# A change to a kernel

A Trainium2 kernel in raw Bass. Each change is traced through the code before it is run; then its result is given, and at the end why.

## The inputs

From the reference program:

~~~python
kernel_name = 'mk_vit_tower_d4_tok_img256_r4_e3ad93'
~~~

The reference program's inputs, by name, type and shape:

~~~text
x: float32 [4, 64, 64, 64]
L0_tok_norm_w: float32 [64]
L0_tok_norm_b: float32 [64]
L0_tok_fc_w: float32 [1, 64]
L0_tok_fc_b: float32 [1]
L0_attn_W_fx: float32 [512, 64]
L0_attn_b_fx: float32 [512]
L0_attn_W_x: float32 [512, 64]
L0_attn_b_x: float32 [512]
L0_attn_W_slice: float32 [64, 64]
L0_attn_b_slice: float32 [64]
L0_attn_temperature: float32 [1, 8, 1, 1]
L0_attn_hy_in_w: float32 [1168, 512]
L0_attn_hy_conv_w: float32 [640, 3]
L0_attn_hy_conv_b: float32 [640]
L0_attn_hy_dt_bias: float32 [8]
L0_attn_hy_A_log: float32 [8]
L0_attn_hy_D: float32 [8]
L0_attn_hy_fcD_w: float32 [8, 512]
L0_attn_hy_norm_w: float32 [512]
L0_attn_hy_out_w: float32 [512, 512]
L0_attn_out_w: float32 [64, 512]
L0_attn_out_b: float32 [64]
L0_ffn_Wr: float32 [64, 8]
L0_ffn_br: float32 [8]
L0_ffn_W1: float32 [8, 64, 128]
L0_ffn_b1: float32 [8, 128]
L0_ffn_W2: float32 [8, 128, 64]
L0_ffn_b2: float32 [8, 64]
L0_ffn_gamma: float32 [64]
L0_ffn_beta: float32 [64]
L1_attn_ln_w: float32 [2, 64]
L1_attn_ln_b: float32 [2, 64]
L1_attn_in_w: float32 [2, 256, 64]
L1_attn_out_w: float32 [2, 64, 128]
L1_attn_conv_w_f: float32 [2, 128, 4]
L1_attn_conv_b_f: float32 [2, 128]
L1_attn_xproj_w_f: float32 [2, 48, 128]
L1_attn_dt_w_f: float32 [2, 128, 16]
L1_attn_dt_b_f: float32 [2, 128]
L1_attn_A_log_f: float32 [2, 128, 16]
L1_attn_Dp_f: float32 [2, 128]
L1_attn_conv_w_r: float32 [2, 128, 4]
L1_attn_conv_b_r: float32 [2, 128]
L1_attn_xproj_w_r: float32 [2, 48, 128]
L1_attn_dt_w_r: float32 [2, 128, 16]
L1_attn_dt_b_r: float32 [2, 128]
L1_attn_A_log_r: float32 [2, 128, 16]
L1_attn_Dp_r: float32 [2, 128]
L1_attn_normf_w: float32 [64]
L1_attn_normf_b: float32 [64]
L1_ffn_attention_mask: float32 [8, 1, 1, 1024]
L1_ffn_wr: float32 [64, 1]
L1_ffn_br: float32 [1]
L1_ffn_w1: float32 [64, 256]
L1_ffn_b1: float32 [256]
L1_ffn_w2: float32 [256, 64]
L1_ffn_b2: float32 [64]
L2_attn_A: float32 [64]
L2_attn_Bv: float32 [64]
L2_attn_C: float32 [64, 48]
L2_attn_M: float32 [48, 8, 1]
L2_attn_M_phi_plus: float32 [24, 64, 64]
L2_attn_M_phi_minus: float32 [24, 64, 64]
L2_ffn_router_w1: float32 [64, 32]
L2_ffn_router_b1: float32 [32]
L2_ffn_router_w2: float32 [32, 6]
L2_ffn_router_b2: float32 [6]
L2_ffn_expert_w1: float32 [6, 64, 64]
L2_ffn_expert_b1: float32 [6, 64]
L2_ffn_expert_w2: float32 [6, 64, 64]
L2_ffn_expert_b2: float32 [6, 64]
L2_ffn_expert_w3: float32 [6, 64, 64]
L2_ffn_expert_b3: float32 [6, 64]
L3_attn_A_diag: float32 [64]
L3_attn_B: float32 [64, 64, 2]
L3_attn_C: float32 [64, 64, 2]
L3_attn_D: float32 [64]
L3_attn_dt: float32 [64]
L3_ffn_Wq_pk: float32 [64, 512]
L3_ffn_pk_keys: float32 [2, 64, 8, 32]
L3_ffn_Wq: float32 [64, 512]
L3_ffn_keys_table: float32 [32768, 64]
L3_ffn_values_table: float32 [32768, 64]
L3_ffn_Wo: float32 [512, 64]
~~~

## The kernel

This version passes the check below. Parts that the changes do not touch are left out, as marked.

~~~python
from contextlib import ExitStack
import numpy as np
import concourse.bass as bass
from concourse import mybir
ALU = mybir.AluOpType
ACT = mybir.ActivationFunctionType
F32 = mybir.dt.float32
I32 = mybir.dt.int32
U32 = mybir.dt.uint32
AX = mybir.AxisListType.X
P = 128
B, D, SEQ = 4, 64, 2048
TOK = B * SEQ
NT = TOK // P
TPB = SEQ // P
CH = 512
# ... lines 17 to 19 left out
class Scope:
# ... lines 21 to 26 left out
    def __exit__(self, *e):
        done = self.ctx.__exit__(*e)
        if self.sems and e[0] is None:
# ... lines 30 to 35 left out
    def sb(self, name, shape, dt=F32):
        return self.ctx.enter_context(self.nc.sbuf_tensor(f"{self.name}_{name}", list(shape), dt))
    def ps(self, name, shape, dt=F32):
        return self.ctx.enter_context(self.nc.psum_tensor(f"{self.name}_{name}", list(shape), dt))
    def sem(self, name, pool_dma=False):
        self.sems.append(self.ctx.enter_context(self.nc.semaphore(f"{self.name}_{name}")))
        if pool_dma:
            self.pool_sems.append(self.sems[-1])
        return self.sems[-1]
# ... lines 45 to 48 left out
def norm_turn(nc, name, h, hn, ident, hT=None, ln=None):
    with Scope(nc, name) as s:
# ... lines 51 to 54 left out
        normed, turns, copied = s.sem("normed"), s.sem("turns"), s.sem("copied")
# ... lines 56 to 83 left out
        def _(act):
# ... lines 85 to 93 left out
            if hT is not None:
                for c in range(NC):
                    act.wait_ge(turns, c + 1)
                    act.activation(hT[0:D, c * CH:(c + 1) * CH], turned[c % 2][:].rearrange("d a p -> d (a p)"),
                                   ACT.Copy).then_inc(copied, 1)
        if hT is not None:
            @block.tensor
            def _(pe):
                for c in range(NC):
# ... lines 103 to 107 left out
                    last.then_inc(turns, 1)
# ... lines 109 to 112 left out
def pack_cols(spec):
    at, n = {}, 0
    for name, rows, cols in spec:
        at[name] = (rows, n, cols)
# ... lines 117 to 121 left out
def select_top(nc, name, score, keep, k, ones, upper, rank=None):
    cols = score.shape[2]
    with Scope(nc, name) as s:
        trial, key, sign, took = (s.sb(n, [P, B], I32) for n in ("trial", "key", "sign", "took"))
        at = s.sb("at", [P, B, cols])
# ... lines 127 to 146 left out
        def _(dve):
            done = [0]
            def count_where(op, values):
# ... lines 150 to 152 left out
                dve.tensor_reduce(count[:], at[:], AX, ALU.add).then_inc(counted, 1)
# ... lines 154 to 227 left out
def image_scores(nc, A, xt, score, ident):
    rows = A["l0_rows"]
    with Scope(nc, "l0i") as s:
# ... lines 231 to 235 left out
        loaded, turns = s.sem("loaded"), s.sem("turns")
# ... lines 237 to 241 left out
        def _(sp):
            sp.dma_start(par[:], rows.broadcast_to((P, 3 * D + 1))).then_inc(loaded, 16)
            for b in range(B):
                if b >= 2:
                    sp.wait_ge(turns, G * (b - 1))
                sp.dma_start(img[:, b % 2, :], A["l0_x"][b]).then_inc(imaged[b % 2], 16)
        @block.tensor
        def _(pe):
            for b in range(B):
                pe.wait_ge(imaged[b % 2], 16 * (b // 2 + 1))
                for g in range(G):
# ... lines 253 to 258 left out
                    last.then_inc(turns, 1)
        @block.scalar
        def _(act):
            for k in range(B * G):
                act.wait_ge(turns, k + 1)
                act.activation(xt[:, 8 * k:8 * k + 8, :], turned[k % 2][:], ACT.Copy).then_inc(copied, 1)
# ... lines 265 to 296 left out
HD, GS, HI = 8, 64, 512
NSTATE, HK = 64, 3
CJ = HI // P
CIN = 2 * HI + 2 * NSTATE + 2 * HD
BL = B * GS
# ... lines 302 to 310 left out
def slice_weights(nc, A, h, ident, ones, swT, raw):
    with Scope(nc, "pw") as s0:
# ... lines 313 to 344 left out
        with nc.Fori(0, B) as b:
            with Scope(nc, "pb") as u:
# ... lines 347 to 350 left out
                T = u.ps("T", [D, CH])
# ... lines 352 to 355 left out
                made, lowered, expd, ready = u.sem("made"), u.sem("lowered"), u.sem("expd"), u.sem("ready")
# ... lines 357 to 398 left out
                def _(act):
                    def fetch(c):
# ... lines 401 to 403 left out
                        act.activation(hTt[0:D, c % 2, :], T[:], ACT.Copy).then_inc(fetched, 1)
                    def keep(t):
                        act.wait_ge(flipped, t + 1)
                        act.activation(swT[:, b, :, t * P:(t + 1) * P], X2[t % 2][:], ACT.Copy).then_inc(kept, 1)
                    act.wait_ge(copied, 1)
                    fetch(0)
                    for t in range(TPB):
# ... lines 411 to 413 left out
                        act.activation(sw[:, t % 2], sw[:, t % 2], ACT.Exp).then_inc(expd, 1)
# ... lines 415 to 418 left out
                def _(dve):
# ... lines 420 to 427 left out
                    for t in range(TPB):
                        if t + 1 < TPB:
                            lower(t + 1)
                        dve.wait_ge(expd, t + 1)
# ... lines 432 to 445 left out
def mixer_inputs(nc, A, ident, raw, xcv, zs, dt_dram, dA_dram):
    with Scope(nc, "qi") as s0:
        uT = s0.sb("uT", [P, CJ, BL])
        with Scope(nc, "qa") as s:
# ... lines 450 to 454 left out
            loaded, flipped, copied, made, scaled = (s.sem(n) for n in ("loaded", "flipped", "copied", "made", "scaled"))
# ... lines 456 to 461 left out
            def _(pe):
# ... lines 463 to 467 left out
                for b in range(B):
                    pe.wait_ge(copied, b + 1)
                    if b >= 2:
                        pe.wait_ge(scaled, b - 1)
# ... lines 472 to 475 left out
                for b in range(B):
                    pe.wait_ge(scaled, b + 1)
# ... lines 478 to 482 left out
            def _(act):
                for b in range(B):
                    act.wait_ge(flipped, b + 1)
                    act.activation(rawT[:, b, :], R[0:D + 1, b, :], ACT.Copy).then_inc(copied, 1)
            @block.vector
            def _(dve):
                for b in range(B):
# ... lines 490 to 495 left out
                    dve.tensor_tensor(us[:, b, :].rearrange("g (h d) -> g h d", h=HD), U[b % 2][:, :, 0:D], bc(den[:], D),
                                      ALU.mult).then_inc(scaled, 1)
# ... lines 498 to 501 left out
        with Scope(nc, "qp") as s:
# ... lines 503 to 508 left out
            T = s.ps("T", [2 * HD, BL])
# ... lines 510 to 527 left out
            def _(pe):
# ... lines 529 to 532 left out
                for g, m in groups:
                    at = HI + (g * P if g <= CJ else HI + NSTATE)
# ... lines 535 to 544 left out
            def _(act):
                act.wait_ge(loaded, 48)
                act.wait_ge(made, 1)
                act.activation(dt[:], T[:], ACT.Identity, bias=dpar[:, 0:1]).then_inc(mag, 1)
                act.activation(e[:], T[:], ACT.Abs, bias=dpar[:, 0:1]).then_inc(mag, 1)
                act.wait_ge(mag, 2)
                act.activation(e[:], e[:], ACT.Exp, scale=-1.0).then_inc(mag, 1)
                act.wait_ge(mag, 3)
                act.activation(q[:], e[:], ACT.Ln, bias=1.0).then_inc(mag, 1)
                act.wait_ge(negd, 1)
                act.activation(dpar[:, 2:3], dpar[:, 1:2], ACT.Exp).then_inc(negd, 1)
                act.wait_ge(softd, 1)
                act.wait_ge(negd, 3)
                act.activation(dA[:], dt[:], ACT.Exp, scale=dpar[:, 2:3]).then_inc(mag, 1)
                act.wait_ge(zeroed, 1)
                act.wait_ge(made, 2)
                for g, m in groups:
                    act.activation(pad[0:m, g, :, HK - 1:], X[0:m, g, :].rearrange("p (b l) -> p b l", b=B),
                                   ACT.Copy).then_inc(copied, 1)
# ... lines 564 to 594 left out
def mixer_scan(nc, A, ident, xcv, zs, dt_dram, dA_dram, ow):
    with Scope(nc, "qs") as s:
# ... lines 597 to 610 left out
        crossed, mixed, mixer, squared = s.sem("crossed"), s.sem("mixed"), s.sem("mixer"), s.sem("squared")
# ... lines 612 to 616 left out
        def _(sp):
# ... lines 618 to 623 left out
            for b in range(B):
                if b >= 2:
                    sp.wait_ge(mixed, b - 1)
                sp.dma_start(dA[:, b % 2], dA_b[b:b + 1].broadcast_to((GS, 2 * HD, GS))).then_inc(decayed[b % 2], 16)
        @block.tensor
        def _(pe):
            pe.wait_ge(params, 80)
            for b in range(B):
# ... lines 632 to 641 left out
                pe.wait_ge(mixed, b + 1)
# ... lines 643 to 665 left out
        def _(act):
            for b in range(B):
# ... lines 668 to 670 left out
                act.activation(ygT[:, :, b * GS:(b + 1) * GS], G1[:], ACT.Copy).then_inc(copied, 1)
        @block.vector
        def _(dve):
            dve.tensor_copy(eye[:], bm(ident[0:GS, 0:GS], HD))
            dve.wait_ge(params, 80)
            for b in range(B):
# ... lines 677 to 702 left out
                dve.tensor_tensor(mt[:, :, 0:GS - 1], mt[:, :, 0:GS - 1], dec[:, 1, :, 1:GS], ALU.add).then_inc(mixed, 1)
# ... lines 704 to 759 left out
def l0_ffn(nc, A, h, ident, ones, upper, dram):
    with Scope(nc, "l0f") as s0:
# ... lines 762 to 771 left out
        with nc.Fori(0, B) as b:
            with Scope(nc, "l0b") as u:
# ... lines 774 to 779 left out
                T = [u.ps(f"T{i}", [P, 4, D]) for i in range(2)]
                placed = u.sem("placed")
                fetched, mixed, made, active = u.sem("fetched", pool_dma=True), u.sem("mixed"), u.sem("made"), u.sem("active")
# ... lines 783 to 785 left out
                def _(pool):
                    pool.wait_ge(placed, 1)
# ... lines 788 to 796 left out
                def _(pe):
# ... lines 798 to 811 left out
                    pe.wait_ge(mixed, 1)
# ... lines 813 to 825 left out
                def _(act):
                    def bias(c):
# ... lines 828 to 830 left out
                        act.activation(yT[:, c % 2, :], Y[c % 2][:], ACT.Identity, bias=b2s[:, 0:1]).then_inc(biased, 1)
                    act.wait_ge(fetched, 32 * K0)
                    act.wait_ge(mixed, 1)
                    for k in range(4 * K0):
# ... lines 835 to 837 left out
                        act.activation(hid[:, k % 2, :], X2[k % 2][:], ACT.Gelu,
                                       bias=w2[:, k % K0, D:D + 1]).then_inc(active, 1)
# ... lines 840 to 843 left out
                def _(dve):
                    dve.tensor_copy(at1[:], rows1[:, b])
                    dve.tensor_copy(at2[:], rows2[:, b]).then_inc(placed, 1)
# ... lines 847 to 852 left out
                    dve.tensor_tensor(w2m[:], w2[:, :, 0:D], bc(mw[:], D), ALU.mult).then_inc(mixed, 1)
# ... lines 854 to 863 left out
def route(nc, A, hT, ones, ident, chosen, rows1, rows2, par):
    with Scope(nc, "l0r") as s:
# ... lines 866 to 872 left out
        loaded, meaned, made, ready, expd = (s.sem(n) for n in ("loaded", "meaned", "made", "ready", "expd"))
# ... lines 874 to 898 left out
        def _(act):
            for i in range(2):
                act.wait_ge(ready, i + 1)
                act.activation(p[:], p[:], ACT.Exp, accum_out=red[:, 1:2]).then_inc(expd, 1)
            act.wait_ge(ready, 3)
            act.activation(sh[:, 1:2], sh[:, 1:2], ACT.Exp).then_inc(expd, 1)
        @block.vector
        def _(dve):
            def softmax(i):
# ... lines 908 to 911 left out
                dve.wait_ge(expd, i + 1)
# ... lines 913 to 917 left out
            dve.tensor_scalar(mean[:], mean[:], 1.0 / SEQ, None, ALU.mult).then_inc(meaned, 1)
# ... lines 919 to 938 left out
            dve.wait_ge(expd, 3)
# ... lines 940 to 951 left out
DI, DS, DR, DC, LAYERS = 2 * D, 16, 16, 4, 2
# ... lines 953 to 992 left out
def mamba_layer(nc, A, layer, hh, ident, sel, c_dram):
    PD = DC + 1 + 1 + 1 + DS
    with Scope(nc, f"m{layer}w") as s:
# ... lines 996 to 998 left out
        with Scope(nc, f"m{layer}p") as u:
# ... lines 1000 to 1012 left out
            def _(act):
                act.wait_ge(capped, 1)
                act.activation(negA[:], negA[:], ACT.Exp).then_inc(raised, 1)
# ... lines 1016 to 1020 left out
def mamba_batch(nc, layer, b, hh, ident, sel, inw, outw, par, negA, xpw, dtw, c_dram):
    hh_b = hh[:].rearrange("p (b t) d -> p b t d", b=B)
    pad = DC - 1
    with Scope(nc, f"m{layer}") as u:
# ... lines 1025 to 1053 left out
        def _(sp):
# ... lines 1055 to 1057 left out
            for k in range(2 * DS):
# ... lines 1059 to 1063 left out
                sp.dma_start(wide_c[:, k % CRING], c_dram[r, n:n + 1, :].broadcast_to((P, SEQ))).then_inc(c_in[k % CRING], 16)
        @block.gpsimd
        def _(pool):
            pool.memset(x[:, 0:pad], 0.0)
            pool.memset(x[:, pad + SEQ:], 0.0).then_inc(zeroed, 1)
# ... lines 1069 to 1138 left out
        def _(act):
            act.activation(turn_me, hh_b[:, b], ACT.Copy).then_inc(fetched, 1)
            for c in range(4):
                act.wait_ge(flipped, c + 1)
                act.activation(hT[:, ch(c)], W[0:D, 1, ch(c)], ACT.Copy).then_inc(turned, 1)
            act.wait_ge(zeroed, 1)
            for c in range(4):
                act.wait_ge(projected, c + 1)
                act.activation(x[:, pad + c * CH:pad + (c + 1) * CH], W[:, 0, ch(c)], ACT.Copy).then_inc(taken, 1)
            act.activation(gate[:], W[:, 1], ACT.Silu)
            for r in range(2):
                for c in range(4):
                    act.wait_ge(convd, 4 * r + c + 1)
                    act.activation(xc[:, r, ch(c)], work[r][:, ch(c)], ACT.Silu,
                                   bias=par[:, r, DC:DC + 1]).then_inc(silud, 1)
                for c in range(4):
                    act.wait_ge(listed, 4 * r + c + 1)
                    act.activation(listf[:, r, ch(c)], W[:, r, ch(c)], ACT.Copy)
                    act.activation(split[:, r, ch(c)], W[:, r, ch(c)], ACT.Copy).then_inc(rounded, 1)
                for c in range(4):
                    act.wait_ge(dtraw, 4 * r + c + 1)
                    act.activation(dt[:, r, ch(c)], W[:, r, ch(c)], ACT.Identity, bias=par[:, r, DC + 1:DC + 2])
                    act.activation(dtx[:, r, ch(c)], W[:, r, ch(c)], ACT.Abs,
                                   bias=par[:, r, DC + 1:DC + 2]).then_inc(mag, 1)
# ... lines 1163 to 1166 left out
                for c in range(4):
                    act.activation(dA[:, r, ch(c)], dtx[:, r, ch(c)], ACT.Ln, bias=1.0).then_inc(logd, 1)
                act.wait_ge(left, r + 1)
                act.activation(split[64:P, r], listf[64:P, r], ACT.Copy).then_inc(rounded2, 1)
            act.wait_ge(dtd, 8)
            for k in range(2 * DS):
# ... lines 1173 to 1175 left out
                act.activation(dA[:, k % 2], dt[:, r], ACT.Exp, scale=negA[:, r, n:n + 1]).then_inc(decayed, 1)
# ... lines 1177 to 1180 left out
        def _(dve):
            def conv(r):
                for c in range(4):
                    dve.wait_ge(taken, c + 1 if r == 0 else 4)
                    for i in range(DC):
                        at = (i if r == 0 else 2 * pad - i) + c * CH
# ... lines 1187 to 1236 left out
def l1_ffn(nc, A, h, ident, ones, upper, dram):
    keep_n = SEQ // 2 - 1
    with Scope(nc, "l1f") as s0:
# ... lines 1240 to 1263 left out
        with nc.Fori(0, B) as b:
            with Scope(nc, "l1b") as u:
# ... lines 1266 to 1298 left out
                def _(act):
                    for k in range(8):
# ... lines 1301 to 1303 left out
                        act.activation(hid[:, k // 2 % 2, k % 2, :], X2[k % 2][:], ACT.Gelu_apprx_tanh,
                                       bias=b1[:, k % 2:k % 2 + 1]).then_inc(active, 1)
# ... lines 1306 to 1316 left out
SK, ST, TAPS = 48, D, 8
# ... lines 1318 to 1322 left out
def l2_attn(nc, A, h, ident, dram):
    with Scope(nc, "l2a") as s0:
# ... lines 1325 to 1328 left out
        with Scope(nc, "l2m") as s:
# ... lines 1330 to 1332 left out
            loaded, scaled, made = s.sem("loaded"), s.sem("scaled"), s.sem("made")
# ... lines 1334 to 1342 left out
            def _(pe):
                pe.wait_ge(scaled, 1)
# ... lines 1345 to 1350 left out
            def _(dve):
# ... lines 1352 to 1359 left out
                dve.tensor_tensor(cb[:, 0, first:first + 1], cb[:, 0, first:first + 1], csum[:, 0:1],
                                  ALU.add).then_inc(scaled, 1)
# ... lines 1362 to 1371 left out
        with nc.Fori(0, B) as b:
            with Scope(nc, "l2r") as u:
# ... lines 1374 to 1378 left out
                T = u.ps("T", [P, TPB, D])
# ... lines 1380 to 1383 left out
                def _(sp):
# ... lines 1385 to 1387 left out
                    sp.dma_start(late[0:D, TAPS:TAPS + SEQ], hT_b[:, b, :]).then_inc(loaded, 16)
                    sp.dma_start(late[D:P, TAPS + 1:TAPS + SEQ], hT_b[:, b, 0:SEQ - 1]).then_inc(loaded, 16)
# ... lines 1390 to 1411 left out
                def _(pe):
                    pe.wait_ge(loaded, 64)
                    for q in range(TP):
                        for c in range(2):
                            at = TAPS + 1 - 2 * q + c * SEQ // 2
# ... lines 1417 to 1431 left out
def l2_ffn(nc, A, h, ident, dram):
    with Scope(nc, "l2f") as s0:
# ... lines 1434 to 1437 left out
        with nc.Fori(0, B) as b:
            with Scope(nc, "l2b") as u:
# ... lines 1440 to 1445 left out
                prob, top, idx = u.sb("prob", [P, TPB, 8]), u.sb("top", [P, TPB, 8]), u.sb("idx", [P, TPB, 8], U32)
# ... lines 1447 to 1457 left out
                ready, expd, iotad = u.sem("ready"), u.sem("expd"), u.sem("iotad")
# ... lines 1459 to 1504 left out
                def _(act):
                    act.activation(hT_c[:], hT_b[:, b], ACT.Copy).then_inc(fetched, 1)
                    act.wait_ge(loaded, 16 * 8)
                    for c in range(4):
                        act.wait_ge(routed, c + 1)
                        act.activation(rh[:, c * CH:(c + 1) * CH], R[:], ACT.Relu, bias=rb1[:, 0:1]).then_inc(relued, 1)
                    act.wait_ge(ready, 1)
                    act.activation(prob[:, :, 0:E2], prob[:, :, 0:E2], ACT.Exp).then_inc(expd, 1)
                    act.wait_ge(diffed, 1)
                    act.activation(sh[:, :, 1], sh[:, :, 1], ACT.Exp).then_inc(weighed, 1)
                    for n in range(24):
# ... lines 1516 to 1519 left out
                        act.activation(a1[:, q, :] if layer == 0 else a2[:, c % 2, q, :], X2[n % 2][:], ACT.Relu,
                                       bias=b12[:, layer, q:q + 1]).then_inc(active, 1)
                @block.vector
                def _(dve):
# ... lines 1524 to 1535 left out
                    dve.wait_ge(expd, 1)
# ... lines 1537 to 1578 left out
def l3_attn(nc, A, h, ident, dram):
    with Scope(nc, "l3x") as s0:
        hn, hT = s0.sb("hn", [P, NT, D]), s0.sb("hT", [D, TOK])
        norm_turn(nc, "l3xn", h, hn, ident, hT)
        with Scope(nc, "l3y") as s:
# ... lines 1584 to 1618 left out
            def _(act):
# ... lines 1620 to 1622 left out
                for c in range(NC):
                    act.wait_ge(made, c + 1)
                    act.activation(u[:, c * CH:(c + 1) * CH], X[c % 2][:], ACT.Copy, scale=DTS).then_inc(driven, 1)
# ... lines 1626 to 1714 left out
G2 = 2 * HEADS
GATHERED = (5, 5, 5, 5)
G_HEADS = [(b, n) for b in range(B) for n in range(GATHERED[b])]
D_HEADS = [(b, n) for b in range(B) for n in range(GATHERED[b], HEADS)]
PERIOD, BEFORE = 20, (0, 2, 4, 5, 8, 9, 10, 12, 14, 16, 18, 19)
LAG, UNITS_FROM, PIECES_FROM = 6, 12, 9
# ... lines 1721 to 1730 stand in the diff
    with Scope(nc, "l3f") as s0:
        hT = s0.sb("hT", [P, TOK // 2])
        with Scope(nc, "l3g") as s:
            hn, hT0 = s.sb("hn", [P, NT, D]), s.sb("hT0", [D, TOK])
            norm_turn(nc, "l3n", h, hn, ident, hT0)
            with Scope(nc, "l3d") as u:
# ... lines 1737 to 1804 left out
def first_piece(s):
    return TILES * DQ * (s - PIECES_FROM) // (QUAD * QUADS)
# ... lines 1807 to 1820 left out
def mix_heads(nc, table, h, hT, ident, ones, wsim, iota, wq, wo, mask, lanes, sel, counts, push, least):
    wsim_h = wsim[:].rearrange("d (p h k) -> d h p k", p=2, h=HEADS)
    picks, attends = pick_order(), attend_order()
    kinds = [attends[n // QUAD] for n in range(QUAD * QUADS)]
    depth = [QUAD * (kinds[n][1] % QUAD) + n % QUAD for n in range(QUAD * QUADS)]
    chunk0 = [0]
    for i in depth:
        chunk0.append(chunk0[-1] + i // 4 + 1)
    def quad_of(kind, g):
        return gather_quad(g) if kind == "g" else dense_quad(g)
    def tile_at(s):
        n = s - QUAD * LAG
        return n if 0 <= n < QUAD * QUADS else None
    def pick_at(s):
        return (s // QUAD, s % QUAD) if 0 <= s < QUAD * QUADS else (None, None)
    def pieces(s):
        return list(range(max(first_piece(s), 0), max(min(first_piece(s + 1), TILES * DQ), 0)))
    def copies(s):
        j = COPIES * (s - UNITS_FROM - 1)
        return range(max(j, 0), max(min(j + COPIES, QUAD * TOPK * GQ), 0))
    def unit_summed(s):
        ends = [j // TOPK for j in copies(s - 1) if j % TOPK == TOPK - 1]
        return ends[0] if ends else None
    def dense_picked(s, by):
# ... lines 1845 to 1854 stand in the diff
            spare = not spare and not wide(s)
            if spare:
                second.add(k)
    def extras(s):
        uses = []
        if made_at(s):
            kind, g = made_at(s)
            uses += [(x, kind, g) for x in (("q", "kv", "vo") if kind == "g" else ("q", "vo"))]
        if dense_picked(s, 5) is not None:
# ... lines 1864 to 1867 left out
        if dense_picked(s, 7) is not None:
            uses.append(("inverse", dense_picked(s, 7)))
        return uses
    def chunks(s):
        return depth[tile_at(s)] // 4 + 1 if tile_at(s) is not None else 0
    def turns(s):
        return max(chunks(s), len(pieces(s)), len(extras(s)))
    T_uses = [("sim", 0)]
    for s in range(STEPS):
        for c in range(turns(s)):
            if c < chunks(s):
                T_uses.append(("flip", tile_at(s), c))
            T_uses += extras(s)[c:c + 1]
    T_at = {use: n for n, use in enumerate(T_uses)}
    with Scope(nc, "l3m") as u:
# ... lines 1883 to 1888 left out
        part, side = u.sb("part", [P, 2, QUAD, TOPK], U32), u.sb("side", [P, 2, QUAD, TOPK])
        rowf, row = u.sb("rowf", [P, QUAD, TOPK]), u.sb("row", [P, RING, QUAD, TOPK], U32)
        low, total, inv = u.sb("low", [P, 2, QUAD]), u.sb("total", [P, 2, QUAD]), u.sb("inv", [P, QUAD])
        weight, unused = u.sb("weight", [P, RING, QUAD, TOPK]), u.sb("unused", [P, QUAD, TOPK])
        got, spread = u.sb("got", [P, GOT, TOPK, KV]), u.sb("spread", [P, 2, KV, TOPK])
        kv = u.sb("kv", [P, 3, QUAD, KV])
# ... lines 1895 to 1902 stand in the diff
        mid, tail = u.sb("mid", [P, 2, CH], BF16), u.sb("tail", [P, 2, CH], BF16)
        diag, invT = u.sb("diag", [P, QUAD, P]), u.sb("invT", [P, 2, CH])
        V, W, stage = u.sb("V", [P, CH], BF16), u.sb("W", [P, CH]), u.sb("stage", [KV, CH])
        S, T = u.ps("S", [P, SEQ]), u.ps("T", [P, CH])
        O, DX, acc = u.ps("O", [P, CH]), u.ps("DX", [P, CH]), u.ps("acc", [P, CH])
        picked, found, weighed = u.sem("picked"), u.sem("found"), u.sem("weighed")
        shared, parted, summed = u.sem("shared"), u.sem("parted"), u.sem("summed")
        t_made, t_taken = u.sem("t_made"), u.sem("t_taken")
        scored, peaked, expd, mixed, scaled = (u.sem(n) for n in ("scored", "peaked", "expd", "mixed", "scaled"))
        ranked, highd, leftd = u.sem("ranked"), u.sem("highd"), u.sem("leftd")
        midd, taild, diagd, inverted = u.sem("midd"), u.sem("taild"), u.sem("diagd"), u.sem("inverted")
        levelled, lifted, crossed = u.sem("levelled"), u.sem("lifted"), u.sem("crossed")
        grown, blended = u.sem("grown"), u.sem("blended")
        staged, placed = u.sem("staged"), u.sem("placed")
        tabled = [u.sem(f"tabled{i}") for i in range(4)]
        gathered = [[u.sem(f"gathered{b}{v}", pool_dma=True) for v in range(GOT)] for b in range(B)]
        block = u.ctx.enter_context(nc.Block())
        UNITS = QUAD * GQ
        PER_B = UNITS // B
        def arrived(unit):
            return gathered[unit // PER_B][unit % GOT], 16 * TOPK * (unit % PER_B // GOT + 1)
        def key_rows(kind, c):
            return D if c in ((1, 3) if kind == "g" else (1, 2)) else 0
        def table_load(d):
            return 3 * (d // QUAD) + (0, 1, 1, 2)[d % QUAD]
        def cols(kind, g):
            b, n, c = quad_of(kind, g)
            lo = b % 2 * SEQ + c * CH
# ... lines 1931 to 1946 left out
        def _(pool):
            for unit in range(UNITS):
                if unit % QUAD == 0:
                    pool.wait_ge(found, unit // QUAD + 1)
                if unit >= GOT:
                    pool.wait_ge(parted, unit - GOT + 1)
# ... lines 1953 to 1960 left out
        def _(pe):
            def fresh_T(*use):
                if T_at[use]:
                    pe.wait_ge(t_taken, T_at[use])
# ... lines 1965 to 1972 left out
            def make_q(kind, g):
                base, n, c, lo = cols(kind, g)
                fresh_T("q", kind, g)
                pe.matmul(T[:], wq[base:base + D, n, :], hT[base:base + D, lo:lo + CH],
                          start=True, stop=True).then_inc(t_made, 1)
            def make_kv(kind, g):
                pe.wait_ge(summed, QUAD * (g + 1))
                fresh_T("kv", kind, g)
                for t in range(QUAD):
                    last = pe.transpose(T[:, t * P:(t + 1) * P], kv[:, g % 3, t, :], ident[:])
                last.then_inc(t_made, 1)
            def make_vo(kind, g):
                base, n, c, lo = cols(kind, g)
                v = D - key_rows(kind, c)
                if kind == "d":
                    pe.wait_ge(placed, g + 1)
                fresh_T("vo", kind, g)
                for t in range(QUAD):
                    at = c * CH + t * P
                    last = pe.matmul(T[:, t * D:(t + 1) * D], kvT[kind][v:v + D, at:at + P], wo[v:v + D, n, :],
                                     start=True, stop=True)
                last.then_inc(t_made, 1)
            def scores(n, behind):
                kind, g = kinds[n]
                i, slot = depth[n], n // QUAD % 2
                t = n % QUAD
                if n:
                    pe.wait_ge(expd, n)
                if i >= 3 * QUAD and behind:
                    pe.wait_ge(grown, behind)
                pe.wait_ge(t_taken, T_at["vo", kind, g] + 1)
                for c in range(i // 4 + 1):
                    hi, k = min((i + 1) * P, (c + 1) * CH), key_rows(kind, c)
                    last = pe.matmul(S[:, c * CH:hi], qT[k:k + D, slot, t * P:(t + 1) * P],
                                     kvT[kind][k:k + D, c * CH:hi], start=True, stop=True)
                last.then_inc(scored, 1)
# ... lines 2009 to 2023 stand in the diff
            def bank(k):
                return S[:, 3 * CH:] if k in second else DX[:]
            def other(k):
                return k > 0 and (k in second) != (k - 1 in second)
            def level(k):
# ... lines 2029 to 2039 left out
            def blend(k):
# ... lines 2041 to 2043 left out
                if tile == 0 and k:
                    pe.wait_ge(staged, k // TILES)
# ... lines 2046 to 2055 left out
            def turn_dense(name, d):
# ... lines 2057 to 2059 left out
                for t in range(QUAD):
                    last = pe.transpose(T[:, t * P:(t + 1) * P], x[:, t].rearrange("p s k -> p (s k)"), ident[:])
                last.then_inc(t_made, 1)
            def spread_inverse(d):
                pe.wait_ge(diagd, d + 1)
                fresh_T("inverse", d)
                for t in range(QUAD):
                    last = pe.matmul(T[:, t * P:(t + 1) * P], ones[:], diag[:, t, :], start=True, stop=True)
                last.then_inc(t_made, 1)
            def extra(use):
                if use[0] == "sim":
                    similarities(use[1])
                elif use[0] == "q":
                    make_q(*use[1:])
                elif use[0] == "kv":
                    make_kv(*use[1:])
                elif use[0] == "vo":
                    make_vo(*use[1:])
                elif use[0] == "inverse":
                    spread_inverse(use[1])
                else:
# ... lines 2081 to 2094 stand in the diff
                    if c < chunks(s):
                        flip(n, c)
                    if c < len(todo):
                        cross(todo[c])
                    if c < chunks(s):
                        mixing(n, c)
                    for use in extras(s)[c:c + 1]:
# ... lines 2102 to 2107 stand in the diff
                act.wait_ge(t_made, T_at[use] + 1)
            def take_similar(p):
                next_T("sim", p)
                if p >= 2:
                    act.wait_ge(picked, p - 1)
                act.activation(sim[:, p % 2], T[:].rearrange("p (t s k) -> p t s k", t=QUAD, s=2),
                               ACT.Copy).then_inc(t_taken, 1)
            def weigh(p):
                kind, g = picks[p]
                act.wait_ge(picked, p + 1)
                for t in range(QUAD):
                    out = weight[:, g % RING, t, :] if kind == "g" else unused[:, t, :]
                    last = act.activation(out, final[:, p % 2, t, :], ACT.Exp, bias=low[:, p % 2, t:t + 1],
                                          accum_out=total[:, p % 2, t:t + 1])
                last.then_inc(weighed, 1)
            def part_up(some):
                for k in some:
# ... lines 2125 to 2131 left out
                    copy = act.activation(spread[:, unit % 2, :, j], got[:, unit % GOT, j, :], ACT.Copy,
                                          scale=weight[:, g % RING, t, j:j + 1])
                    if j == TOPK - 1:
                        copy.then_inc(parted, 1)
            def take_q(kind, g, slot):
                c = g % QUAD
                next_T("q", kind, g)
                act.activation(qT[:, slot, :], T[:], ACT.Copy, scale=float(D) ** -0.5).then_inc(t_taken, 1)
                if kind == "d":
                    act.wait_ge(staged, g + 1)
                    act.activation(kvT["d"][:, c * CH:(c + 1) * CH], stage[:], ACT.Copy).then_inc(placed, 1)
            def take_kv(kind, g):
                c = g % QUAD
                next_T("kv", kind, g)
                act.activation(kvT["g"][:, c * CH:(c + 1) * CH], T[:], ACT.Copy).then_inc(t_taken, 1)
            def take_vo(kind, g):
                c = g % QUAD
                next_T("vo", kind, g)
                act.activation(vo[kind][:, 4 * c:4 * c + 4, :], T[:, 0:QUAD * D].rearrange("p (t d) -> p t d", d=D),
# ... lines 2151 to 2161 stand in the diff
                if k >= 2:
                    act.wait_ge(mixed, k - 1)
                to = (min(4 * c + 4, depth[n] + 1) - 4 * c) * P
                act.activation(probT[:, k % 2, 0:to], T[:, 0:to], ACT.Copy).then_inc(t_taken, 1)
            def lift(k):
                act.wait_ge(levelled, k + 1)
                act.activation(V[:], S[:, 3 * CH:] if k in second else DX[:], ACT.Relu, bias=least[:], scale=-1.0).then_inc(lifted, 1)
            def grow(k):
                act.wait_ge(crossed, k + 1)
                act.activation(W[:], S[:, 3 * CH:] if k in second else DX[:], ACT.Exp).then_inc(grown, 1)
            def take_ranks(d):
                next_T("ranks", d)
                act.activation(ranksT[:, d % 2, :], T[:], ACT.Copy).then_inc(t_taken, 1)
            def take_centred(d):
# ... lines 2176 to 2178 left out
                act.activation(shown[:], T[:], ACT.Copy).then_inc(t_taken, 1)
                act.drain()
                act.activation(high[:, d % 2, :], shown[:], ACT.Copy).then_inc(highd, 1)
            def round_left(d):
                act.wait_ge(leftd, d + 1)
                act.activation(mid[:, d % 2, :], shown[:], ACT.Copy).then_inc(midd, 1)
                act.wait_ge(inverted, d + 1)
                for t in range(QUAD):
                    last = act.activation(diag[:, t, :], ident[:], ACT.Copy, scale=inv[:, t:t + 1])
                last.then_inc(diagd, 1)
            def take_inverse(d):
                next_T("inverse", d)
                if d >= 2:
                    act.wait_ge(staged, d - 1)
                act.activation(invT[:, d % 2, :], T[:], ACT.Copy).then_inc(t_taken, 1)
            def take_extra(use, slot):
                if use[0] == "sim":
                    take_similar(use[1])
                elif use[0] == "q":
                    take_q(*use[1:], slot)
                elif use[0] == "kv":
                    take_kv(*use[1:])
                elif use[0] == "vo":
                    take_vo(*use[1:])
                elif use[0] == "ranks":
                    take_ranks(use[1])
                elif use[0] == "centred":
                    take_centred(use[1])
                else:
                    take_inverse(use[1])
            take_similar(0)
# ... lines 2210 to 2228 stand in the diff
                p, t = pick_at(s - 1)
                if t == QUAD - 1:
                    weigh(p)
                if dense_picked(s, 6) is not None:
                    round_left(dense_picked(s, 6))
        @block.vector
        def _(dve):
# ... lines 2236 to 2290 left out
            def decode(g, slot, half):
# ... lines 2292 to 2316 left out
                dve.tensor_scalar(row[:, g % RING], rowf[:], float(n * KEYS * KEYS), None, ALU.add).then_inc(found, 1)
# ... lines 2318 to 2324 left out
            def share(p):
                kind, g = picks[p]
                dve.wait_ge(weighed, p + 1)
                if kind == "d":
                    if g:
                        dve.wait_ge(diagd, g)
                    dve.reciprocal(inv[:], total[:, p % 2, :]).then_inc(inverted, 1)
                    return
                dve.reciprocal(total[:, p % 2, :], total[:, p % 2, :])
                dve.drain()
                dve.tensor_tensor(weight[:, g % RING], weight[:, g % RING], bc(total[:, p % 2, :], TOPK),
# ... lines 2336 to 2344 left out
            def peak(n):
                dve.wait_ge(scored, n + 1)
                i = depth[n]
                at = S[:, i * P:(i + 1) * P]
                dve.tensor_tensor(at, at, mask[:], ALU.add)
                dve.drain()
                if n >= 2:
                    dve.wait_ge(expd, n - 1)
                dve.tensor_reduce(nmax[:, n % 2:n % 2 + 1], S[:, 0:(i + 1) * P], AX, ALU.max,
                                  negate=True).then_inc(peaked, 1)
# ... lines 2355 to 2364 stand in the diff
                if g:
                    dve.wait_ge(placed, g)
# ... lines 2367 to 2383 stand in the diff
                kind, g = picks[p] if p is not None else (None, None)
                if kind:
                    dve.drain()
                    if t == 0:
                        dve.wait_ge(t_taken, T_at["sim", p] + 1)
                    top(t, p % 2)
# ... lines 2390 to 2394 left out
                if d is not None:
# ... lines 2396 to 2398 left out
                if d is not None:
# ... lines 2400 to 2411 left out
                if when is not None and when >= 2:
                    store(held)
                unit = unit_summed(s)
                if unit is not None:
# ... lines 2416 to 2451 left out
        h, ident = s.sb("h", [P, NT, D]), s.sb("ident", [P, P])
# ... lines 2453 to 2546 left out
~~~

## The check

Each version is built for the chip and then run in the instruction-level simulator with its race detector on. The run must end, and the outputs must be finite and agree with the reference within bounds. A version can fail by a data race, a semaphore race, a deadlock, NaN or inf, wrong values, a read of memory that it has not written, or a refusal by the build. The simulator fills memory that was never written with NaN and refuses most reads of bytes that still belong to an earlier tile.

## Change 1, to the kernel above

~~~diff
--- before.py
+++ after.py
@@ -1721,10 +1721,11 @@
 QUAD = 4
 DQ, GQ = QUAD * len(D_HEADS), QUAD * len(G_HEADS)
 QUADS = DQ + GQ
-STEPS = QUAD * (QUADS + LAG) + 1
+STEPS = QUAD * (QUADS + LAG) + 2
 TILES = KEYS * KEYS // P
 COPIES = TOPK * GQ // QUADS
-GOT, RING = 4, 5
+GOT, RING = 3, 5
+SLOTS, AHEAD = 4, 3
 ABSENT = 99.0
 APART = 256.0
 def l3_ffn(nc, A, h, ident, ones, dram):
@@ -1845,10 +1846,10 @@
         p, t = pick_at(s - by)
         return picks[p][1] if t == 0 and picks[p][0] == "d" else None
     def made_at(s):
-        n = tile_at(s + 2)
+        n = tile_at(s + AHEAD)
         return kinds[n] if n is not None and n % QUAD == 0 else None
     def wide(s):
-        return any(n is not None and depth[n] >= 3 * QUAD for n in (tile_at(s), tile_at(s + 1)))
+        return any(n is not None and depth[n] >= 3 * QUAD for n in (tile_at(s + 1), tile_at(s + 2)))
     second, spare = set(), False
     for s in range(STEPS):
         for k in pieces(s):
@@ -1895,8 +1896,8 @@
         kvT = {k: u.sb(f"kvT_{k}", [KV, SEQ]) for k in "gd"}
         vo = {k: u.sb(f"vo_{k}", [P, TPB, D]) for k in "gd"}
         qT = u.sb("qT", [P, 2, CH])
-        prob, probT = u.sb("prob", [P, SEQ]), u.sb("probT", [P, 2, CH])
-        nmax, psum, pinv = u.sb("nmax", [P, 2]), u.sb("psum", [P, 2]), u.sb("pinv", [P, 2])
+        prob, probT = u.sb("prob", [P, 2, SEQ]), u.sb("probT", [P, 2, CH])
+        nmax, psum, pinv = u.sb("nmax", [P, 2]), u.sb("psum", [P, SLOTS]), u.sb("pinv", [P, 2])
         values, centred = u.sb("values", [P, TILES, KV]), u.sb("centred", [P, QUAD, 2, KEYS])
         ranks, shown = u.sb("ranks", [P, QUAD, 2, KEYS]), u.sb("shown", [P, CH])
         ranksT, high = u.sb("ranksT", [P, 2, CH], BF16), u.sb("high", [P, 2, CH], BF16)
@@ -2009,15 +2010,15 @@
             def flip(n, c):
                 fresh_T("flip", n, c)
                 for a in range(4 * c, min(4 * c + 4, depth[n] + 1)):
-                    last = pe.transpose(T[:, (a % 4) * P:(a % 4 + 1) * P], prob[:, a * P:(a + 1) * P], ident[:])
+                    last = pe.transpose(T[:, (a % 4) * P:(a % 4 + 1) * P], prob[:, n % 2, a * P:(a + 1) * P], ident[:])
                 last.then_inc(t_made, 1)
             def mixing(n, c):
                 kind, g = kinds[n]
                 pe.wait_ge(t_taken, T_at["flip", n, c] + 1)
-                if n >= 1 and c == 0:
-                    pe.wait_ge(scaled, n)
+                if n >= SLOTS and c == 0:
+                    pe.wait_ge(scaled, n - SLOTS + 1)
                 for a in range(4 * c, min(4 * c + 4, depth[n] + 1)):
-                    last = pe.matmul(O[:, n % 2 * D:(n % 2 + 1) * D],
+                    last = pe.matmul(O[:, n % SLOTS * D:(n % SLOTS + 1) * D],
                                      probT[:, (chunk0[n] + c) % 2, (a % 4) * P:(a % 4 + 1) * P], vo[kind][:, a, :],
                                      start=(a == 0), stop=(a == depth[n]))
                 last.then_inc(mixed, 1)
@@ -2081,14 +2082,12 @@
                     turn_dense(*use)
             similarities(0)
             for s in range(STEPS):
-                n, nxt = tile_at(s), tile_at(s + 1)
+                n, later = tile_at(s), tile_at(s + 2)
                 todo = pieces(s)
                 if todo:
                     onward(todo[0])
                 elif pieces(s - 1):
                     blend(TILES * DQ - 1)
-                if nxt is not None:
-                    scores(nxt, max((k + 1 for k in second if k < first_piece(s)), default=0))
                 if n is not None:
                     pe.wait_ge(expd, n + 1)
                 for c in range(turns(s)):
@@ -2102,6 +2101,8 @@
                         extra(use)
                     if c + 1 < len(todo):
                         onward(todo[c + 1])
+                if later is not None:
+                    scores(later, max((k + 1 for k in second if k < first_piece(s + 1)), default=0))
         @block.scalar
         def _(act):
             def next_T(*use):
@@ -2151,11 +2152,11 @@
                                ACT.Copy).then_inc(t_taken, 1)
             def attend(n):
                 act.wait_ge(peaked, n + 1)
-                if n >= 2:
-                    act.wait_ge(scaled, n - 1)
+                if n >= SLOTS:
+                    act.wait_ge(scaled, n - SLOTS + 1)
                 to = (depth[n] + 1) * P
-                act.activation(prob[:, 0:to], S[:, 0:to], ACT.Exp,
-                               bias=nmax[:, n % 2:n % 2 + 1], accum_out=psum[:, n % 2:n % 2 + 1]).then_inc(expd, 1)
+                act.activation(prob[:, n % 2, 0:to], S[:, 0:to], ACT.Exp, bias=nmax[:, n % 2:n % 2 + 1],
+                               accum_out=psum[:, n % SLOTS:n % SLOTS + 1]).then_inc(expd, 1)
             def take_flip(n, c):
                 k = chunk0[n] + c
                 next_T("flip", n, c)
@@ -2210,19 +2211,22 @@
             for s in range(STEPS):
                 n, todo = tile_at(s), pieces(s)
                 mine, share = copies(s), -(-COPIES // 4)
-                if n is not None:
-                    attend(n)
+                coming, middle = tile_at(s + 1), turns(s) // 2
                 if todo:
                     lift(todo[0])
                 part_up(mine[0:share])
+                if coming is not None and turns(s) == 0:
+                    attend(coming)
                 for c in range(turns(s)):
                     if c < chunks(s):
                         take_flip(n, c)
                     if c < len(todo):
                         grow(todo[c])
                     for use in extras(s)[c:c + 1]:
-                        take_extra(use, (s + 2 - QUAD * LAG) // QUAD % 2)
+                        take_extra(use, (s + AHEAD - QUAD * LAG) // QUAD % 2)
                     part_up(mine[(c + 1) * share:(c + 2) * share])
+                    if c == middle and coming is not None:
+                        attend(coming)
                     if c + 1 < len(todo):
                         lift(todo[c + 1])
                 part_up(mine[(turns(s) + 1) * share:])
@@ -2355,10 +2359,10 @@
             def scale(n):
                 at = quad_of(*kinds[n])[0] * TPB + depth[n]
                 dve.wait_ge(expd, n + 1)
-                dve.reciprocal(pinv[:, n % 2:n % 2 + 1], psum[:, n % 2:n % 2 + 1])
+                dve.reciprocal(pinv[:, n % 2:n % 2 + 1], psum[:, n % SLOTS:n % SLOTS + 1])
                 dve.drain()
                 dve.wait_ge(mixed, chunk0[n + 1])
-                dve.scalar_tensor_tensor(h[:, at, :], O[:, n % 2 * D:(n % 2 + 1) * D], pinv[:, n % 2:n % 2 + 1],
+                dve.scalar_tensor_tensor(h[:, at, :], O[:, n % SLOTS * D:(n % SLOTS + 1) * D], pinv[:, n % 2:n % 2 + 1],
                                          h[:, at, :], ALU.mult, ALU.add).then_inc(scaled, 1)
             def store(g):
                 dve.wait_ge(blended, TILES * (g + 1))
@@ -2367,17 +2371,17 @@
                 dve.wait_ge(t_taken, T_at["inverse", g] + 1)
                 dve.tensor_tensor(stage[:], acc[:], invT[:, g % 2, :], ALU.mult).then_inc(staged, 1)
             for s in range(STEPS):
-                n = tile_at(s)
+                coming = tile_at(s + 1)
                 todo = pieces(s)
                 done = [(i, k // TILES - 1) for i, k in enumerate(todo) if k and k % TILES == 0]
                 if not todo and pieces(s - 1):
                     done = [(0, DQ - 1)]
                 when, held = done[0] if done else (None, None)
-                if n is not None:
-                    peak(n)
+                if coming is not None:
+                    peak(coming)
                 if when == 0:
                     store(held)
-                before = tile_at(s - 1)
+                before = tile_at(s - 2)
                 if before is not None:
                     scale(before)
                 p, t = pick_at(s)
~~~

### Trace

1. The diff, hunk by hunk.
 - Constants: STEPS +1, GOT 4→3 (`got` slots, `gathered` sems), new SLOTS=4, AHEAD=3.
 - `made_at` looks 3 steps ahead; `wide` looks at tiles s+1 and s+2, which decides `second` (bank 3 of S versus DX).
 - `prob` gets two slots, `psum` four.
 - PE: `flip` reads prob slot n%2; `mixing` uses four O slots and waits on `scaled`; `scores(tile s+2)` moves to the end of step s.
 - ACT: `attend` writes prob n%2 and psum n%4, and runs mid-step for tile s+1; the `take_extra` slot uses AHEAD.
 - DVE: `scale` reads psum and O by SLOTS; the loop peaks tile s+1 and scales tile s-2.

2. Sizes. `prob` grows by 2048*4 = 8 KiB per partition and `psum` by 8 bytes. `got` shrinks by TOPK*KV*4 bytes; KV and TOPK are in lines left out. KV is 2D = 128 by `key_rows` and `v = D - key_rows`. `final` is exponentiated over TOPK, so with TOPK=8 the saving is 4 KiB and with 16 it is 8 KiB. The cut of GOT looks made to offset `prob`. The total cannot be formed.
 PSUM: S four banks, T, O, DX, acc one each: eight, unchanged. O uses 4*64 = 256 columns of 512, in range.

3. Tile range. `tile_at(s)` starts at s = QUAD*LAG = 24. The last tile is n = QUAD*QUADS-1 at s = 4*(QUADS+6)-1. DVE scales tile s-2, so the last scale is at s = 4*(QUADS+6)+1, which is STEPS-1 with STEPS = 4*(QUADS+6)+2. All tiles are scaled. Scores of tile 0 come at s=22, attend and peak at s=23, flip at s=24, scale at s=26.

4. Preparation of q and vo. `made_at(s)` with tile_at(s+3)=n, n%4==0: for n=0 this is s=21. The extras of step 21 make q, kv, vo; `scores(0)` at the end of step 22 waits `t_taken >= T_at["vo"]+1`. For quad 1 (n=4): extras at s=25, scores(4) at end of s=26. The slot `(s+3-24)//4%2` at s=21 is 0 and at s=25 is 1, while scores uses n//4%2: 0 and 1. Agreement.
 kv for kind "g" needs `summed >= 4(g+1)`, one step earlier than before. Does the unit summing reach that? UNITS_FROM=12, copies at s begin at j = COPIES*(s-13). COPIES = TOPK*GQ//QUADS; GQ=4*20=80, D_HEADS = B*HEADS-20. If HEADS=8, D_HEADS=12, DQ=48, QUADS=128, COPIES=TOPK*80/128 = 0.625*TOPK. Four units need 4*TOPK copies: 6.4 steps, ending at s about 19; with TOPK=8, COPIES=5, j=31 falls in s=13+6=19; unit_summed(20) is unit 3. PE kv at step 21, so the sum of step 20 precedes it.
 Later g quads: PERIOD 20 and BEFORE with 12 entries interleave 32 quads per batch; unit g's quad ends at copy 32(g+1)-1, step 13+floor((32g+31)/5), summed one step later. Attend position of gather quad g must satisfy 21+4*pos ≥ roughly 14+6.4(g+1). The order is left out; pos must be about 1.6g. g=19: summed at 14+floor(639/5)=141; the position must be at least 30 of 32 to give 21+120=141. BEFORE's last dense entries are at 18, 19; with 12 dense placed "before" gather quad indices, all 12 precede gather 19, so gather 19 has pos 31: 145 ≥ 141. g=18: entries ≤18 number 11, pos 29: 137; summed 14+floor(607/5)=135. g=17: entries ≤17: 10, pos 27: 129; summed 14+floor(575/5)=129. Same step. g=16: entries ≤16: 10, pos 26: 125; summed 14+108=122. g=1: entries 0: 1, pos 2: 29; summed 14+12=26. g=3: entries 0,2: pos 5: 41; 14+25=39. g=0: pos 1 (dense before 0): 25; 20. g=7: entries 0,2,4,5: pos 11: 65; 14+51=65, same step. g=6: pos 10: 61; 58. g=11: entries ≤11: 7, pos 18: 93; 14+76=90. g=13: ≤13: 8, pos 21: 105; 14+89=103. g=15: ≤15: 9, pos 24: 117; 14+102=116.

5. The same-step cases g=7 (s=65) and g=17 (s=129). PE's kv in extras of step 65 waits for DVE's sum in step 65. DVE in step 65 first runs peak(tile 42), store, scale(tile 39), top, then the sum. peak needs scores(42), issued at the end of PE step 64. scale(39) needs mixed for tile 39, PE step 63. The sum needs `parted` from ACT: unit_summed(s) is taken from copies(s-1), so step 64 on ACT. DVE can therefore reach its sum without PE's step 65, except through store, which needs blended of an earlier quad. `store` with when==0 comes before and waits `blended` from the onward that begins step 65 on PE, before the extras. With when≥2, store precedes the sum and needs pieces of that step; is PE's onward(todo[when]) behind kv? kv is extras index 1, processed in turn c=1, before onward(todo[2]). If `when` ≥ 2 at s=65 or 129, DVE would wait on PE, which waits for DVE's sum. This needs KEYS, since TILES = KEYS²//128 and pieces = TILES*48/(512) per step. `centred` [P,QUAD,2,KEYS] flattened to CH=512 columns gives KEYS=64, so TILES=32, 3 pieces per step exactly (32*48/512=3). At s=65, first piece is 3*(65-9)=168; pieces 168,169,170; 160 and 192 are the multiples of 32, so no store. At s=129: first is 360; 352 and 384, no store. No cycle.

6. Does d-kind keep its times? make_vo "d" waits `placed >= g+1`, ACT's take_q waits `staged >= g+1`: needs all 32(g+1) pieces. Piece 32(g+1)-1 lies in step 9+floor((32g+31)/3); the store happens when piece k=32(g+1) appears, step 9+floor(32(g+1)/3). g=0: 19. Position of dense 0 is 0: made at 21. Dense i position: BEFORE[i]+i. g=1: store at 9+21=30; pos 2+1=3: 33. g=2: 9+32=41; pos 4+2=6: 45. g=3: 9+42=51; pos 8: 53. g=4: 9+53=62; pos 12: 69. g=5: 9+64=73; pos 14: 77. g=6: 83; pos 16: 85. g=7: 9+85=94; pos 19: 97. g=8: 9+96=105; pos 22: 109. g=9: 115; pos 25: 121. g=10: 126; pos 28: 133. g=11: 137; pos 30: 141. All strictly earlier.

7. vo and kvT overwritten while in use? kvT[kind] chunk c is written by take_kv/take_q at extras of step s for quad at tile s+3. Quads of one kind proceed c=0..3, then the next head starts again at c=0. Its take_vo overwrites vo[kind] blocks 0..3 at step s=n-3+24, while tile n-1 of the preceding quad may mix at step n+23 if it is the same kind. `attends` here orders quads: do positions 0..31 count heads, with four chunks each? DQ, GQ count quads: DQ=4*12=48, GQ=80, QUADS=128. The step-4 position count is thus by head, not quad; with PERIOD 20 and BEFORE over gather quads, 12 dense per 20 gather quads, four periods give 48 and 80. The scan above is the first period of 20 gather quads; later periods shift by 128 steps each, equally on both sides (32 quads*4; 20*6.4; 12*32/3). So steps 5 and 6 hold for all four periods. 

8. Now the reuse. Kinds: first quads d0(pos0), g0(1), g1(2), d1(3), g2(4), g3(5), d2(6), g4(7), d3(8), d4? BEFORE[3]=5 gives pos 8, BEFORE[4]=8 gives 12. So g quad c=3 (g3, pos 5) and g quad c=0 of the next head (g4, pos 7): g4's extras at s=21+28=49; g3's last tile 23 mixes at s=47. Fine. Are there g quads 4m-1 and 4m adjacent? BEFORE contains 0,4,8,12,16, so a dense quad sits between each. Dense d3 (pos 8) and d4 (pos 12), d7 (19) and d8 (22), d11 (30) and the next d0 (32): pos 31 lies between. So the gap is at least one quad of four tiles: rewrite at tile-step n-3, previous same-kind last tile at n-5. ACT's `take` follows PE's flips in order, and PE's extras of step n-3 follow mixing(n-5) in PE order, with t_made carrying it. MATMULs complete in order as the Trainium skill's TensorE page states. Closed.

9. qT slot: quad n/4 of slot parity rewritten at step n-3, readers are scores of tiles n-8..n-5, issued at end of step n-7. Closed via t_made. kvT readers likewise.

10. S as bank and attend/peak. `scores(later)` waits `expd >= n` of its own n, so tile s+1 attended on ACT at middle of step s. PE step s end waits ACT step s: ACT needs PE's earlier turns only. With turns 0, attend runs directly. peak(s+1) on DVE in step s needs scores from step s-1; DVE must reach step s, and before that come DVE step s-1's ops. Does any DVE step s-1 work need PE after the point? `store` when≥2 in step s-1 needs PE pieces of s-1, printed order before scores at the end of s-1. Fine.
 Bank 3: scores(n=s+2) of wide tile writes bank 3 at end of step s; `wide(s)` now covers s+1 and s+2. Pieces of step s use `second` only if neither tile s+1 nor s+2 is wide. Tile s+1 sits in S during step s until attended; tile s+2 is written at its end. But onward for step s+1's todo[0] is issued after; pieces at s+1 checked against s+2, s+3. Tile s+2 in S then: covered. Wait value: second pieces k < first_piece(s+1), all of step s: `grown` behind. ACT grows them in step s, all before the end of its turns; no ACT dependence on scores(s+2). Closed. Does a second piece at s+1 follow a wide tile s+1's read? PE's scores(s+2) waited expd ≥ s+2, meaning tiles through s+1 attended. Closed; for s at the last tiles, a missing `scores` drops that wait, but by then no pieces are left.

11. prob slot. attend(n) writes slot n%2 at step n-1, last read by flip(n-2) at step n-2. Its only printed guards: `scaled >= n-3`, `peaked >= n+1`. Flips of tile n-2 were all taken by ACT itself in its step n-2 (`next_T("flip", n, c)` waits t_made), so they have completed before attend(n). psum slot n%4 was read by scale(n-4), which `scaled >= n-3` covers. Closed.

12. GOT=3: UNITS = 320, PER_B = 80, not a multiple of 3. Is `arrived` still exact? For unit 80: v=2, count 0//3+1 = 1; 81: v=0, count 1; 82: v=1, count 1; 83: v=2, count 3//3+1 = 2. Any three consecutive units use distinct v, so each count rises by one per use. Pool waits `parted >= unit-2`, the reader of that slot. Closed.

13. O. Columns n%4*64, 256 columns of one bank, all four slots in the same 2 KiB bank and all quadrants. Formerly `pe.wait_ge(scaled, n)` made every mixing(n) wait until tile n-1 was read out. Now mixing(n) waits `scaled >= n-3`, so only tile n-4 is out. Does anything else hold mixing(n) off scale(n-1), scale(n-2) or scale(n-3)? For n=10: PE in step 34 waits expd≥11 and flips taken. DVE in step 34 does peak(11), then scale(8), which waits `mixed >= chunk0[9]`, already met in PE step 32, and reads O columns 0..63 through `scalar_tensor_tensor`. PE meanwhile runs matmuls into O columns 128..191. PE's only link to DVE in that step's start is expd≥11, hence peaked≥11, done in DVE step 33. Scale(8) comes after that and nothing carries it to PE before mixing(10). Different columns, same bank, different engines, unordered: the Trainium skill's PSUM page says guard by bank × quadrant, and that disjoint columns still collide.

14. Weighing. Data values, slots and order of waits trace clean, and no cycle was found. The first thing met is the O bank: mixing(n) against scale(n-2), in the same step for nearly every tile, with the former full wait removed. Whether the detector sees disjoint columns is the remaining doubt; a bank conflict counts as a data race. The forecast is a data race on O's PSUM bank.

Verdict before the run: it fails with a data race (chance of passing: 27 in 100).

### Result

The version failed with a data race.

~~~text
PsumBankConflict: PSUM bank conflict (core 0): PE WRITE(l3m_O) and the earlier DVE READ(l3m_O) both use PSUM bank 5, partitions 0-31, and nothing orders them: the earlier instruction is DVE instruction #4407 and engine PE is only synchronized with DVE instructions through #4403.
Prior Instruction I-80059 : DVE TensorScalarPtr wait:S[l3m_mixed]>=1 out=[dt.float32@tower_h_set:[[4096, 128], [1, 64]]] in=[dt.float32@l3m_O_set:[[512, 128], [1, 64]], dt.float32@l3m_pinv_set:[[2, 128], [1, 1]], dt.float32@tower_h_set:[[4096, 128], [1, 64]]] op0=AluOpType.mult reverse0=False op1=AluOpType.add reverse1=False apply_transpose=False is_tensor_scalar_addr=False is_scalar_tensor_tensor=True is_tensor_tensor_scan=False negate_second_output=False  update:S[l3m_scaled]++1
Current Instruction I-27743 :  PE Matmult wait:S[l3m_t_taken]>=23 out=[dt.float32@l3m_O_set+128:[[512, 128], [1, 64]]] in=[dt.float32@l3m_vo_d_set:[[1024, 128], [1, 64]], dt.float32@l3m_probT_set:[[1024, 128], [1, 128]]] start_tensor_calc=True stop_tensor_calc=False tile_size=(128, 128) tile_position=(0, 0) 
~~~

## Trying a fix

Step 13 found it: `mixing(2)` writes `l3m_O_set+128` in bank 5 while `scale(0)`, waiting on `mixed` 1, reads slot 0; PE knows DVE only through #4403, not #4407. Each readout needs ordering against both neighbouring writes: after `mixing(n + 1)`, before `mixing(n + 2)`.

~~~diff
--- before.py
+++ after.py
@@ -2016,6 +2016,6 @@
                 kind, g = kinds[n]
                 pe.wait_ge(t_taken, T_at["flip", n, c] + 1)
-                if n >= SLOTS and c == 0:
-                    pe.wait_ge(scaled, n - SLOTS + 1)
+                if n >= 2 and c == 0:
+                    pe.wait_ge(scaled, n - 1)
                 for a in range(4 * c, min(4 * c + 4, depth[n] + 1)):
                     last = pe.matmul(O[:, n % SLOTS * D:(n % SLOTS + 1) * D],
@@ -2362,5 +2362,5 @@
                 dve.reciprocal(pinv[:, n % 2:n % 2 + 1], psum[:, n % SLOTS:n % SLOTS + 1])
                 dve.drain()
-                dve.wait_ge(mixed, chunk0[n + 1])
+                dve.wait_ge(mixed, chunk0[min(n + 2, QUAD * QUADS)])
                 dve.scalar_tensor_tensor(h[:, at, :], O[:, n % SLOTS * D:(n % SLOTS + 1) * D], pinv[:, n % 2:n % 2 + 1],
                                          h[:, at, :], ALU.mult, ALU.add).then_inc(scaled, 1)
~~~

`scale(n)` now sits between `mixing(n + 1)` and `mixing(n + 2)`, so no write of O meets a read. `scale(s - 2)` needs only mixing of the step before and comes before the current step's first mixing, so no cycle appears; `min` covers the last tile. `start` of the next group clears bits, not data, as `make_vo` already relies on. A hidden fault in the moved `scores` remains the larger risk. Chance of passing: 77 in 100.

The patched version passed the check.

The run confirms the pair of waits; the patched version was not run on a chip. It cures the fault. The first try's "after `mixing(n + 1)`, before `mixing(n + 2)`" is one ordered place: a readout between `mixing(n)` and `mixing(n + 1)` is ordered too, though with DVE scaling tile s-2 it would deadlock: PE's mixing in step s-1 would wait for a readout that DVE reaches only after `peak(coming)` of step s, which waits for the `scores` at the end of PE's step s-1. Given up is the slack of four O slots; two would now do. `psum` keeps its four.

## Why change 1 failed

The rule is that of the Trainium skill's PSUM page: two engines may not be in one bank and quadrant unordered, disjoint columns included. Before the change, `pe.wait_ge(scaled, n)` had the preceding tile read out before the bank was written again. By that page, accesses that overlap on a chip raise `PSUM_COLLISION`, and colliding reads mostly return wrong data.

The trace in hindsight. Step 13 decided it. Its example n = 10 is valid, but n = 2 comes first: for tiles below `SLOTS` the changed `mixing` has no `scaled` wait at all.

Step 7 is false at "by head, not quad": each position is one quad of four tiles. `DQ` and `GQ` count quads, 48 + 80 = 128 with `HEADS` taken as 8, so there are four periods of 32 quads. Step 4 is also false at "The extras of step 21 make q, kv, vo" and "PE kv at step 21": quad 0 is dense, as step 8 places d0 first and the message's tile 2 reads `l3m_vo_d_set`. `extras` makes no kv for a dense quad, and by step 4's own order the first kv comes at step 25.

Step 2 inferred KV and tried two values of TOPK; steps 4 to 8 rested on HEADS 8, TOPK 8 and an order of quads whose function is left out. The result settles step 14's doubt: the detector does object to disjoint columns in one bank.

To carry over. When a change loosens a wait between matmuls and the engine reading their output, by adding column slots, check whether those slots share a PSUM bank and quadrant. If they do, the read must still be ordered with every write to that bank and quadrant, whichever of the two comes first.
